# A change to a kernel

A Trainium2 kernel in raw Bass. Each change is traced through the code before it is run; then its result is given, and at the end why.

## The inputs

From the reference program:

~~~python
kernel_name = 'mk_macaron_d1_jaxref_r8_d5aca3'
_drawn_inputs = setup_inputs
def setup_inputs(seed: int=0):
    np.random.seed(seed)
    _w = jnp.asarray
    def _L0_attn_setup():
        import jax, jax.numpy as jnp
        import numpy as np
        EMBED = 128
        HEADS = 16
        HDIM = EMBED // HEADS
        B, S = (4, 512)
        key = jax.random.key(seed)
        ks = jax.random.split(key, 11)
        scale = 1.0 / np.sqrt(EMBED)
        def lin(k):
            return jax.random.uniform(k, (EMBED, EMBED), jnp.float32, -scale, scale)
        def bias(k):
            return jax.random.uniform(k, (EMBED,), jnp.float32, -scale, scale)
        return {'x': jax.random.normal(ks[0], (B, S, EMBED), jnp.float32), 'Wq': lin(ks[1]), 'bq': bias(ks[2]), 'Wk': lin(ks[3]), 'bk': bias(ks[4]), 'Wv': lin(ks[5]), 'bv': bias(ks[6]), 'Wg': lin(ks[7]), 'bg': bias(ks[8]), 'Wo': lin(ks[9]), 'bo': bias(ks[10])}
    _L0_attn_in = _L0_attn_setup()
    def _L0_ffn_setup():
        import jax, jax.numpy as jnp
        import numpy as np
        B, T, D, F, E = (4, 256, 128, 512, 8)
        key = jax.random.key(seed)
        k = jax.random.split(key, 7)
        x = jax.random.normal(k[0], (B, T, D), dtype=jnp.float32)
        wr = jax.random.normal(k[1], (D,), dtype=jnp.float32)
        br = jnp.zeros((), dtype=jnp.float32)
        W1 = jax.random.normal(k[2], (E, D, F), dtype=jnp.float32) * 0.02
        b1 = jnp.zeros((E, F), dtype=jnp.float32)
        W2 = jax.random.normal(k[3], (E, F, D), dtype=jnp.float32) * 0.02
        b2 = jnp.zeros((E, D), dtype=jnp.float32)
        return {'x': x, 'wr': wr, 'br': br, 'W1': W1, 'b1': b1, 'W2': W2, 'b2': b2}
    _L0_ffn_in = _L0_ffn_setup()
    _d = {'L0_attn_x': _L0_attn_in['x'], 'L0_attn_Wq': _L0_attn_in['Wq'], 'L0_attn_bq': _L0_attn_in['bq'], 'L0_attn_Wk': _L0_attn_in['Wk'], 'L0_attn_bk': _L0_attn_in['bk'], 'L0_attn_Wv': _L0_attn_in['Wv'], 'L0_attn_bv': _L0_attn_in['bv'], 'L0_attn_Wg': _L0_attn_in['Wg'], 'L0_attn_bg': _L0_attn_in['bg'], 'L0_attn_Wo': _L0_attn_in['Wo'], 'L0_attn_bo': _L0_attn_in['bo'], 'L0_ffn_wr': _L0_ffn_in['wr'], 'L0_ffn_br': _L0_ffn_in['br'], 'L0_ffn_W1': _L0_ffn_in['W1'], 'L0_ffn_b1': _L0_ffn_in['b1'], 'L0_ffn_W2': _L0_ffn_in['W2'], 'L0_ffn_b2': _L0_ffn_in['b2']}
    _x0 = _d['L0_attn_x']
    _d['L0_attn_x'] = jax.random.normal(jax.random.fold_in(jax.random.key(seed), 1), (8, 256, 128), dtype=_x0.dtype)
    del _x0
    return _d
def setup_inputs(seed=0):
    import zlib
    import numpy as np
    out = dict(_drawn_inputs(seed))
    spreads = {'L0_ffn_b1': (0.0, 0.1), 'L0_ffn_b2': (0.0, 0.1)}
    factors = {'L0_attn_bq': 4.332, 'L0_attn_bk': 3.913, 'L0_attn_bo': 47.369, 'L0_ffn_W1': 2.799}
    for name, (base, spread) in spreads.items():
        noise = np.random.default_rng([zlib.crc32(name.encode()), seed]).standard_normal(out[name].shape)
        drawn = base * np.exp(spread * noise) if base else spread * noise
        out[name] = jnp.asarray(drawn.astype(out[name].dtype))
    for name, factor in factors.items():
        out[name] = (out[name] * factor).astype(out[name].dtype)
    return out
~~~

## The kernel

This version passes the check below. Parts that the changes do not touch are left out, as marked.

~~~python
from contextlib import ExitStack
from itertools import chain, islice, zip_longest
import numpy as np
import concourse.bass as bass
from concourse import mybir
FP32, FP16, BF16 = mybir.dt.float32, mybir.dt.float16, mybir.dt.bfloat16
I32, U32 = mybir.dt.int32, mybir.dt.uint32
ALU = mybir.AluOpType
ACT = mybir.ActivationFunctionType
AX = mybir.AxisListType
P = 128
B, S, D = 8, 256, 128
E, F = 8, 512
TOKENS = B * S
TT = TOKENS // P
FC = F // P
NX = TT - 1
NT = E + NX
HT = 8
PER_BATCH = S // P
PARTS = ((0, 0, TT), (1, 0, HT), (1, HT, TT - PER_BATCH), (1, TT - PER_BATCH, TT))
HEAD = 8
EPS = 1e-5
# ... lines 24 to 30 stand in the diff
RING = STAGED + SPARED
XIN = 15
FIRST_ROWS = 9
YB = 10
# ... lines 35 to 37 left out
def build(nc, x_d, wq_d, bq_d, wk_d, bk_d, wv_d, bv_d, wg_d, bg_d, wo_d, bo_d,
          wr_d, br_d, w1_d, b1_d, w2_d, b2_d, out_d, sorted_d, y_d):
    ctx = ExitStack()
    with ctx:
        def sb(name, shape, dt=FP32):
            return ctx.enter_context(nc.sbuf_tensor(name, shape, dt))
        def ps(name, shape, dt=FP32):
            return ctx.enter_context(nc.psum_tensor(name, shape, dt))
# ... lines 46 to 54 stand in the diff
            + [spare[:, r * BLOCK:(r + 1) * BLOCK] for r in range(SPARED)]
        blocks = sb("blocks", [P, E, BLOCK])
# ... lines 57 to 66 stand in the diff
        ones16, ones32 = sb("ones16", [P, S], BF16), sb("ones32", [P, P])
        headmask = sb("headmask", [P, P])
# ... lines 69 to 82 stand in the diff
        tot, scan, pre, rank = sb("tot", [P, E * TT]), sb("scan", [P, E * TT]), sb("pre", [P, E * TT]), sb("rank", [P, E * TT])
        beyond, newer0, newer, slot0, slot1, slot2, slot3 = (
            sb(n, [P, E * TT]) for n in ("beyond", "newer0", "newer", "slot0", "slot1", "slot2", "slot3"))
# ... lines 86 to 99 left out
        row_no, tile_no, token_no = sb("row_no", [P, P], FP16), sb("tile_no", [P, TT, NT]), sb("token_no", [P, TT])
        row_hot, tile_hot = sb("row_hot", [P, TT, P], FP16), sb("tile_hot", [P, TT, NT], FP16)
        source = sb("source", [P, NT], I32)
        te = sb("te", [P, 2, NX], I32)
# ... lines 104 to 110 stand in the diff
        ke, kk, vv = (pair(k).rearrange("p b (t n) -> p b t n", t=PER_BATCH) for k in (4, 5, 6))
        kvm = sb("kvm", [P, 2, P])
        bank = [ps(f"bank{i}", [P, 512]) for i in range(8)]
        xt_ps = [bank[i][:, 0:P] for i in (0, 1)]
        h_ps = [bank[i][:].rearrange("p (c n) -> p c n", c=FC) for i in (2, 3, 7)]
        y_ps = [bank[i][:, 0:D] for i in (4, 5)]
        r_ps = bank[6][:, 0:2 * E * TT].rearrange("p (a n) -> p a n", a=2)
        b1_ps = bank[7][:, 0:E * FC]
        source_ps = bank[6][:, 2 * E * TT:2 * E * TT + NT]
        nt_ps = bank[0][:, 0:S]
        q_ps, g_ps = bank[1][:, 0:S], bank[7][:, 0:S]
# ... lines 122 to 128 stand in the diff
        FIRST1, FIRST2 = 1, 1 + len(NORM1)
        norm1_of = lambda t: next(g for g, (t0, m) in enumerate(NORM1) if t0 <= t < t0 + m)
        TURNS = B + 2
        HALF_BATCHES = HT // PER_BATCH
        HALF_TURN = HALF_BATCHES + 2
        x_in = [sem(f"x_in{i}") for i in range(GROUPS)]
        y_in = [sem(f"y_in{i}") for i in range(len(NORM1))]
        route_in, b1_in, b2_in, w_in, wa_in = sem("route_in"), sem("b1_in"), sem("b2_in"), [[sem(f"w{i}_in{k}") for k in range(n)] for i, n in ((1, E // 2), (2, E))], sem("wa_in")
        empty_set, filled = sem("empty_set"), sem("filled")
        rows_out, row_hot_ready, source_done, source_ready = sem("rows_out"), sem("row_hot_ready"), sem("source_done"), sem("source_ready")
        consts_done, dve_step, pool_step = sem("consts_done"), sem("dve_step"), sem("pool_step")
        b1_turned, bias_ready, wa_ready = sem("b1_turned"), sem("bias_ready"), sem("wa_ready")
        var_ready, pow_ready, rstd_ready = sem("var_ready"), sem("pow_ready"), sem("rstd_ready")
# ... lines 142 to 148 stand in the diff
        stored = [[sem(f"f{f}_stored{u}") for u in range(YB)] for f in range(2)]
        x1_ready = sem("x1_ready")
        n2_ready, nt_done, nt_copied = sem("n2_ready"), sem("nt_done"), sem("nt_copied")
        q_done, g_done, kv_done = sem("q_done"), sem("g_done"), sem("kv_done")
        qe_ready, q_ready, g_ready = sem("qe_ready"), sem("q_ready"), sem("g_ready")
        kev_ready, k_ready = sem("kev_ready"), sem("k_ready")
        kvh_done, kvm_ready, at_done, gated_ready = sem("kvh_done"), sem("kvm_ready"), sem("at_done"), sem("gated_ready")
        o_done, x2_ready = sem("o_done"), sem("x2_ready")
# ... lines 157 to 160 left out
        def tile_weights(t):
            return blocks[:, t] if t < E else ring[(t - E) % RING]
# ... lines 163 to 166 left out
        def _(sp):
            for i in range(GROUPS):
                sp.dma_start(xres[:, group(i), :], x_v[:, group(i), :]).then_inc(x_in[i], 16)
                if i == 0:
                    sp.dma_start(wrb[:], wr_d.rearrange("(a n) -> a n", a=1).to_broadcast([P, D])).then_inc(route_in, 16)
                    sp.dma_start(brb[:], br_d.to_broadcast([P, 1])).then_inc(route_in, 16)
# ... lines 173 to 182 stand in the diff
                e = sp.value_load(te[0:1, f, x:x + 1], min_val=0, max_val=E - 1)
                sp.dma_start(ring[x % RING], blocks[:, bass.ds(e, 1), :].rearrange("p a w -> p (a w)")
                             ).then_inc(block_ready[x % RING], 16)
            def rows_in(t):
                if t >= XIN:
                    sp.wait_ge(L[1]["xt_done"], t - XIN + 1)
                    sp.wait_ge(stored[1][(t - XIN) % YB], moved(t - XIN, YB))
                sp.dma_start(xin[:, t % XIN, 0:WIDE], sorted_d[1][t * P:(t + 1) * P, :]).then_inc(xin_ready[1][t % XIN], 16)
            for e in range(0, E, 2):
                sp.dma_start(w1[:, e:e + 2, :], w1_d[e:e + 2].rearrange("e p f -> p e f")).then_inc(w_in[0][e // 2], 16)
            sp.dma_start(b1raw[:], b1_d.rearrange("e (c p) -> (e c) p", p=P)).then_inc(b1_in, 16)
            sp.dma_start(b2raw[:].rearrange("p e d -> p (e d)"),
                         b2_d.rearrange("(a e) d -> a (e d)", a=1).to_broadcast([P, E * D])).then_inc(b2_in, 16)
            for e in range(E):
                sp.dma_start(w2[:, e, :].rearrange("p (c d) -> p c d", c=FC),
                             w2_d[e].rearrange("(c p) d -> p c d", p=P)).then_inc(w_in[1][e], 16)
            sp.wait_ge(routed, 1)
            sp.wait_ge(bias_ready, 1)
            for arrived in chain(*w_in):
                sp.wait_ge(arrived, 16)
            sp.wait_ge(xin_ready[0][FIRST_GATHERS - 1], 16)
            for x in range(EARLY):
                weights(0, x)
# ... lines 206 to 212 stand in the diff
            sp.wait_ge(y_in[-1], 16 * NORM1[-1][1])
            sp.dma_start(sorted_d[1].rearrange("(p k) w -> p k w", p=P),
                         empty_row[:].rearrange("p (a w) -> p a w", a=1).to_broadcast([P, NT, WIDE])).then_inc(filled, 16)
            sp.wait_ge(routed, len(PARTS) + 1)
            for x in range(2):
                weights(1, x)
            for p, (f, t0, t1) in enumerate(PARTS):
                if f == 1:
                    sp.wait_ge(dispatched[p], 16 * (t1 - t0))
            for t in range(FIRST_ROWS):
                rows_in(t)
            late = iter(range(FIRST_ROWS, NT))
# ... lines 225 to 230 left out
            for t in range(NT - YB, NT):
                sp.wait_ge(stored[1][t % YB], moved(t, YB))
        @block.gpsimd
        def _(pool):
            n = [0]
            G = nc.gpsimd
            def step(ins):
                n[0] += 1
                ins.then_inc(pool_step, 1)
# ... lines 240 to 246 stand in the diff
            G.memset(before[:], 0.0)
            G.memset(rows[:, :, ID + 1:ROW], 0.0)
            step(G.memset(headmask[:], 1.0))
            G.iota(rows[:].bitcast(I32)[:, :, ID:ID + 1], pattern=[[P, TT]], base=0, channel_multiplier=1)
            small = dict(channel_multiplier=0, allow_small_or_imprecise_dtypes=True)
            G.iota(expert_no[:], pattern=[[1, E], [0, TT]], base=0, **small)
            G.iota(first_slot[:], pattern=[[P, E], [0, TT]], base=0, **small)
            G.iota(extra_base[:], pattern=[[-P, E]], base=P * E - P, **small)
            G.iota(extra_no[:], pattern=[[1, NX], [0, E]], base=0, **small)
            G.iota(row_no[:], pattern=[[1, P]], base=0, **small)
            G.iota(tile_no[:], pattern=[[0, TT], [1, NT]], base=0, **small)
            G.iota(token_no[:], pattern=[[P, TT]], base=1, channel_multiplier=1, allow_small_or_imprecise_dtypes=True)
            G.affine_select(out=ident32[:], in_=ident32[:], compare_op=ALU.not_equal, fill=1.0, base=0,
                            pattern=[[-1, P]], channel_multiplier=1)
            G.affine_select(out=before[:], in_=before[:], compare_op=ALU.is_ge, fill=1.0, base=0,
                            pattern=[[-1, P]], channel_multiplier=1)
            hm = headmask[:].rearrange("p (g n) -> p g n", n=HEAD)
            step(G.affine_select(out=hm, in_=hm, compare_op=ALU.is_ge, fill=0.0, base=0,
                                 pattern=[[-HEAD, P // HEAD], [0, HEAD]], channel_multiplier=1))
            G.affine_select(out=hm, in_=hm, compare_op=ALU.is_ge, fill=0.0, base=HEAD - 1,
                            pattern=[[HEAD, P // HEAD], [0, HEAD]], channel_multiplier=-1).then_inc(consts_done, 1)
# ... lines 268 to 274 stand in the diff
                    pool.wait_ge(L[0]["xt_done"], t - XIN + 1)
                G.indirect_dma_start(
                    xin[:, t % XIN, 0:D], None, y_d,
                    bass.IndirectOffsetOnAxis(ap=source[:, t:t + 1].bitcast(U32), axis=0)).then_inc(xin_ready[0][t % XIN], 16)
            def gather_y(j):
                G.indirect_dma_start(
                    yin[:, j, :], None, sorted_d[0],
                    bass.IndirectOffsetOnAxis(ap=pos[:, j:j + 1].bitcast(U32), axis=0)).then_inc(y_in[norm1_of(j)], 16)
            def dispatch(p, first=0, last=TT):
                f, t0, t1 = PARTS[p]
                pool.wait_ge(filled, 16)
                pool.wait_ge(routed, p + 1)
                for j in range(t0 + first, min(t0 + last, t1)):
# ... lines 288 to 301 stand in the diff
            for t in range(NT):
                gather_rows(t)
            for t in range(NT - YB, NT):
                pool.wait_ge(stored[0][t % YB], moved(t, YB))
# ... lines 306 to 311 left out
            root(FIRST2)
            dispatch(1, 0, 2)
            root(FIRST2 + 1)
            dispatch(1, 2, 3)
            root(FIRST2 + 2)
# ... lines 317 to 319 left out
            for t in range(NT):
                collect(t)
        @block.scalar
        def _(act):
            A = nc.scalar
            def rows_normal(f, b):
                for j in range(PER_BATCH * b, PER_BATCH * (b + 1)):
                    ins = A.activation(rows[:, j, 0:D], xres[:, j, :], ACT.Identity, bias=shift[2 * f][:, j:j + 1],
                                       scale=rstd[2 * f][:, j:j + 1])
                ins.then_inc(row_ready, 1)
            def rows_to_memory(g):
                act.wait_ge(row_ready, (g + 1) * GT // PER_BATCH)
                act.dma_start(y_d.rearrange("(t p) d -> p t d", p=P)[:, group(g), :], rows[:, group(g), 0:D]).then_inc(rows_out, 16)
# ... lines 333 to 338 left out
            def ffn(f):
                s = L[f]
                def copy_turned(t):
                    act.wait_ge(s["xt_done"], t + 1)
                    if t >= 3:
                        act.wait_ge(s["h_done"], t - 2)
                    A.activation(xt[:, t % 3], xt_ps[t % 2], ACT.Copy).then_inc(s["xt_copied"], 1)
                def hidden(t):
                    w = tile_weights(t)
                    act.wait_ge(s["h_done"], t + 1)
                    if t >= 3:
                        act.wait_ge(s["y_done"], t - 2)
                    for c in range(FC):
                        ins = A.activation(hid[:, t % 3, c, :], h_ps[t % 3][:, c, :], ACT.Relu, bias=w[:, B1 + c:B1 + c + 1])
                    ins.then_inc(s["act_relu"], 1)
# ... lines 354 to 365 left out
            def attention_rows(b):
                act.wait_ge(rstd_ready, FIRST1 + 1 + norm1_of(PER_BATCH * b))
                for j in range(PER_BATCH * b, PER_BATCH * (b + 1)):
                    ins = A.activation(norm[:, j, :], xres[:, j, :], ACT.Identity, bias=shift[1][:, j:j + 1],
                                       scale=rstd[1][:, j:j + 1])
                ins.then_inc(n2_ready, 1)
# ... lines 372 to 381 left out
            for i in range(TURNS):
                k = i % 2
                if i < B:
# ... lines 385 to 387 left out
                    A.activation(qe[:, k], q_ps, ACT.Exp, bias=minus_one[:, 0:1]).then_inc(qe_ready, 1)
# ... lines 389 to 397 left out
                    A.activation(gt[:, k], g_ps, ACT.Tanh, bias=bgh[:, 0:1], scale=0.5).then_inc(g_ready, 1)
# ... lines 399 to 402 left out
                if i == HALF_TURN + 1:
                    act.wait_ge(rstd_ready, FIRST2 + 1)
# ... lines 405 to 408 left out
            for p, t0, t1 in ((p, t0, t1) for p, (f, t0, t1) in enumerate(PARTS) if p >= 2):
                act.wait_ge(rstd_ready, FIRST2 + p)
# ... lines 411 to 414 left out
        def _(pe):
            MM, T = nc.tensor.matmul, nc.tensor.transpose
# ... lines 417 to 419 left out
            def rank_tokens(p):
# ... lines 421 to 423 left out
                MM(r_ps[:, 0, 0:n], before[:], onehot[:, 0:n], start=True, stop=True).then_inc(ranked, 1)
            def find_sources():
                for j in range(TT):
                    pe.wait_ge(row_hot_ready, j + 1)
                    ins = MM(source_ps, row_hot[:, j, :], tile_hot[:, j, :], start=(j == 0), stop=(j == TT - 1))
                ins.then_inc(source_done, 1)
            def ffn(f):
                s = L[f]
                def turn(t):
                    pe.wait_ge(xin_ready[f][t % XIN], moved(t, XIN))
                    if t >= 2:
                        pe.wait_ge(s["xt_copied"], t - 1)
                    T(xt_ps[t % 2], xin[:, t % XIN, 0:D], ident32[:]).then_inc(s["xt_done"], 1)
                def hidden_ready(t):
                    pe.wait_ge(s["act_relu" if on_act(t) else "dve_relu"], t // 2 + 1)
                def first(t):
                    w = tile_weights(t)
                    pe.wait_ge(s["xt_copied"], t + 1)
# ... lines 442 to 449 left out
                    for c in range(FC):
                        ins = MM(h_ps[t % 3][:, c, :], w[:, W1 + c * P:W1 + (c + 1) * P], xt[:, t % 3], start=True, stop=True)
                    ins.then_inc(s["h_done"], 1)
                def second(t):
                    w = tile_weights(t)
# ... lines 455 to 457 left out
                    if t >= 2:
                        pe.wait_ge(s["y_evac"], t - 1)
                    for c in range(FC):
                        ins = MM(y_ps[t % 2], hid[:, t % 3, c, :], w[:, W2 + c * D:W2 + (c + 1) * D],
                                 start=(c == 0), stop=(c == FC - 1))
                    ins.then_inc(s["y_done"], 1)
# ... lines 464 to 467 left out
                for t in range(NT):
                    if t + AHEAD + 1 < NT:
                        turn(t + AHEAD + 1)
                    if t + AHEAD < NT:
# ... lines 472 to 476 left out
            T(b1_ps, b1raw[:], ident32[0:E * FC, 0:E * FC]).then_inc(b1_turned, 1)
            find_sources()
            ffn(0)
            def turn_batch(b):
# ... lines 481 to 483 left out
                for j in range(PER_BATCH):
                    ins = T(nt_ps[:, j * P:(j + 1) * P], norm[:, PER_BATCH * b + j, :], ident32[:])
                ins.then_inc(nt_done, 1)
# ... lines 487 to 493 stand in the diff
                if b >= 1:
# ... lines 495 to 501 stand in the diff
            def project_g(b):
                if b >= 1:
                    pe.wait_ge(g_ready, b)
                MM(g_ps, wa[:, 1, :], nt_sb[:, b % 2], start=True, stop=True).then_inc(g_done, 1)
            def keys_values(b):
# ... lines 507 to 510 left out
                for j in range(PER_BATCH):
                    ins = MM(kvh_ps, kk[:, k, j, :], vv[:, k, j, :], start=(j == 0), stop=(j == PER_BATCH - 1))
                ins.then_inc(kvh_done, 1)
            def attend(b):
# ... lines 515 to 519 left out
                MM(at_ps, kvm[:, k], qt[:, k], start=True, stop=True).then_inc(at_done, 1)
            def project_out(b):
                k = b % 2
                pe.wait_ge(gated_ready, b + 1)
                if b >= 1:
                    pe.wait_ge(x2_ready, b)
                MM(o_ps.rearrange("p t n -> p (t n)"), ones16[:, 0:P], bias_out[:], start=True, stop=False)
                for j in range(PER_BATCH):
                    ins = MM(o_ps[:, j, :], gat[:, k, j * P:(j + 1) * P], wo[:], start=False, stop=j == PER_BATCH - 1)
                ins.then_inc(o_done, 1)
# ... lines 530 to 532 left out
            pe.wait_ge(wa_ready, 1)
# ... lines 534 to 554 left out
        def _(dve):
            n = [0]
            V = nc.vector
            def step(ins):
                n[0] += 1
                ins.then_inc(dve_step, 1)
                dve.wait_ge(dve_step, n[0])
            def signal(ins):
                n[0] += 1
                ins.then_inc(dve_step, 1)
                return n[0]
            def tile_stats(ln, t, m):
                for j in range(t, t + m):
                    ins = V.bn_stats(stats[ln][:, j, :], xres[:, j, :])
                return ins
            def tile_dots(t, m):
                for j in range(t, t + m):
                    ins = V.tensor_tensor_reduce(out=norm[:, j, :], in0=xres[:, j, :], in1=wrb[:], scale=1.0,
                                                 scalar=0.0, op0=ALU.mult, op1=ALU.add, accum_out=dots[:, j:j + 1])
                return ins
            def aggregate(ln, t, m):
# ... lines 576 to 598 stand in the diff
                                       ).then_inc(rstd_ready, 1)
                yield
            def inverse_root(k, pieces=1):
                for _ in inverse_root_levels(k, pieces):
# ... lines 603 to 606 left out
            def spread(a, p):
                return a.rearrange("p (e o) -> p e o", o=1).to_broadcast([P, E, PARTS[p][2] - PARTS[p][1]])
            def raw_key(p):
                f, t0, t1 = PARTS[p]
                v = slice(t0, t1)
                return V.scalar_tensor_tensor(key[:, v], mv[2 * f][:, v, 0], wrsum[:, 0:1], dots[:, v], ALU.mult, ALU.subtract)
            def route_experts(p):
                f, t0, t1 = PARTS[p]
                v, m = slice(t0, t1), t1 - t0
                n = signal(V.tensor_tensor(rgt[:, v], key[:, v], rstd[2 * f][:, v], ALU.mult))
                yield
                dve.wait_ge(dve_step, n)
                V.tensor_scalar(rki[:, v], rgt[:, v], -1.0, brb[:, 0:1], ALU.mult, ALU.add)
                n = signal(V.tensor_scalar(rk[:, v], rgt[:, v], -1.0, brb[:, 0:1], ALU.mult, ALU.add))
# ... lines 621 to 631 left out
                V.tensor_tensor(by_expert(onehot, p), rex[:, v].rearrange("p (a t) -> p a t", a=1).to_broadcast([P, E, m]),
                                expert_no[:, :, 0:m], ALU.is_equal).then_inc(onehot_ready, 1)
                yield
            def route_first(p):
# ... lines 636 to 638 left out
                V.tensor_tensor_scan(scan[:, 0:n], ones32[:, 0:n], r_ps[:, 1, 0:n], 0.0, ALU.mult, ALU.add)
# ... lines 640 to 647 left out
                V.tensor_tensor(by_expert(rank, p), by_expert(pre, p), by_expert(pre, p)[:, :, 0:1].to_broadcast([P, E, m]),
# ... lines 649 to 653 left out
                k = signal(V.tensor_tensor_scan(extra_end[p][:], ones32[:, 0:E], extra[p][:], 0.0, ALU.mult, ALU.add))
# ... lines 655 to 694 left out
            def route_next(p):
# ... lines 696 to 736 left out
                k = signal(V.tensor_tensor(by_expert(newer, p), by_expert(newer0, p), spread(adj[p][:], p), ALU.mult))
# ... lines 738 to 743 left out
                k = signal(V.tensor_tensor(slot3[:, 0:n], slot2[:, 0:n], onehot[:, 0:n], ALU.mult))
# ... lines 745 to 752 left out
                k = signal(V.tensor_tensor(past[p][:], extra_no[:],
                                           added_end[:].rearrange("p (a e) -> p a e", a=1).to_broadcast([P, NX, E]), ALU.is_ge))
# ... lines 755 to 765 left out
            def run(levels):
                for _ in levels:
                    pass
            def first_half_routing():
                yield from inverse_root_levels(FIRST2)
                dve.wait_ge(rstd_ready, FIRST2 + 1)
# ... lines 772 to 774 left out
            def second_part_routing():
                yield from inverse_root_levels(FIRST2 + 1)
                dve.wait_ge(rstd_ready, FIRST2 + 2)
# ... lines 778 to 780 left out
            def slot_sources():
                dve.wait_ge(routed, 1)
                step(V.tensor_scalar(tile_of[:], pos[:], 7, None, ALU.logical_shift_right))
                V.scalar_tensor_tensor(row_of[:], tile_of[:], -float(P), posf[:], ALU.mult, ALU.add)
                step(V.tensor_tensor(tile_hot[:], tile_of[:].rearrange("p (t o) -> p t o", o=1).to_broadcast([P, TT, NT]),
                                     tile_no[:], ALU.is_equal))
                for j in range(TT):
                    V.tensor_scalar(row_hot[:, j, :], row_no[:], row_of[:, j:j + 1], token_no[:, j:j + 1],
                                    ALU.is_equal, ALU.mult).then_inc(row_hot_ready, 1)
                dve.wait_ge(source_done, 1)
                V.tensor_scalar(source[:], source_ps, -1.0, 0.0, ALU.add, ALU.max).then_inc(source_ready, 1)
            def expert_biases():
                dve.wait_ge(b1_turned, 1)
                V.tensor_copy(blocks[:, :, B1:B1 + FC], b1_ps.rearrange("p (e c) -> p e c", e=E))
                dve.wait_ge(b2_in, 16)
# ... lines 796 to 805 stand in the diff
                yield
                dve.wait_ge(dve_step, n)
                n = signal(V.tensor_tensor(bias_rows[:], bias_rows[:], bias_hi[:], ALU.subtract))
                V.tensor_scalar(bias_sel[:], bias_hi[:], ident32[:, 0:1], None, ALU.mult)
                yield
                dve.wait_ge(dve_step, n)
                n = signal(V.tensor_copy(bias_mid[:], bias_rows[:]))
                yield
                dve.wait_ge(dve_step, n)
                V.tensor_tensor(bias_rows[:], bias_rows[:], bias_mid[:], ALU.subtract)
# ... lines 816 to 839 stand in the diff
                def hidden(t):
                    w = tile_weights(t)
                    dve.wait_ge(s["h_done"], t + 1)
                    if t >= 3:
                        dve.wait_ge(s["y_done"], t - 2)
                    for c in range(FC):
                        ins = V.tensor_scalar(hid[:, t % 3, c, :], h_ps[t % 3][:, c, :], w[:, B1 + c:B1 + c + 1], 0.0,
                                              ALU.add, ALU.max)
                    ins.then_inc(s["dve_relu"], 1)
                def output(t):
                    u = t % YB
# ... lines 851 to 862 stand in the diff
                        hidden(t)
                for t in range(NT):
                    if t >= 1:
                        output(t - 1)
                    if f == 1 and t >= NT - 4:
                        add_x2(t - 1)
                    if t + AHEAD < NT and not on_act(t + AHEAD):
# ... lines 870 to 878 stand in the diff
                dve.wait_ge(x_in[i], 16)
                ins = tile_stats(0, GT * i, GT)
            step(ins)
            variance(0, 0, TT)
# ... lines 883 to 888 stand in the diff
            dve.wait_ge(consts_done, 1)
            run(route_experts(0))
# ... lines 891 to 899 left out
            def norm1_levels(g):
                for _ in zip_longest(inverse_root_levels(FIRST1 + g), input_levels(g + 1) if g + 1 < B else ()):
# ... lines 902 to 907 left out
            def levels(k):
                for _ in range(k):
                    next(side, None)
            for i in range(TURNS):
                b, c, d = i - 1, i - 2, i - 3
                if 0 <= d < B - 2:
                    if d >= 1 and d != HALF_BATCHES:
                        dve.wait_ge(dve_step, stats_of)
# ... lines 916 to 926 stand in the diff
                    dve.wait_ge(qe_ready, i + 1)
                    if i >= 2:
                        dve.wait_ge(at_done, i - 1)
                    V.scalar_tensor_tensor(qt[:, k], qe[:, k], 1.0, q_ps, ALU.min, ALU.max).then_inc(q_ready, 1)
# ... lines 931 to 933 left out
                if 0 <= b < B:
# ... lines 935 to 938 left out
                    V.tensor_tensor(kvm[:, k], kvh_ps, headmask[:], ALU.mult).then_inc(kvm_ready, 1)
                levels(slots[1])
# ... lines 941 to 947 stand in the diff
                if i < B:
                    k = i % 2
# ... lines 950 to 955 left out
                if 0 <= b < B:
# ... lines 957 to 961 left out
                    V.scalar_tensor_tensor(gat[:, k], gt[:, k], 1.0, at_ps, ALU.add, ALU.mult).then_inc(gated_ready, 1)
                if i == TURNS - 2:
# ... lines 964 to 973 stand in the diff
                    run(side)
                levels(slots[4])
# ... lines 976 to 984 stand in the diff
            run(route_experts(3))
            run(route_next(3))
# ... lines 987 to 991 left out
def kernel(**inputs):
# ... lines 993 to 1002 left out
    out = nc.dram_tensor("out", (B, S, D), FP32, kind="ExternalOutput").ap()
    sorted_rows = [nc.dram_tensor(f"sorted{f}", (NT * P, WIDTH[f]), FP32, kind="Internal").ap() for f in range(2)]
    y = nc.dram_tensor("y", (TOKENS, D), FP32, kind="Internal").ap()
# ... lines 1006 to 1008 left out
~~~

## The check

Each version is built for the chip and then run in the instruction-level simulator with its race detector on. The run must end, and the outputs must be finite and agree with the reference within bounds. A version can fail by a data race, a semaphore race, a deadlock, NaN or inf, wrong values, a read of memory that it has not written, or a refusal by the build. The simulator fills memory that was never written with NaN and refuses most reads of bytes that still belong to an earlier tile.

## Change 1, to the kernel above

~~~diff
--- before.py
+++ after.py
@@ -24,7 +24,9 @@
 GROUPS = 4
 GT = TT // GROUPS
 ID, ROW, WIDE = D, D + 4, D + 4 + D
-WIDTH = (D, WIDE)
+DOT = D + 1
+PADDED = WIDE + 4
+WIDTH = (D + 4, WIDE)
 W1, W2, B1, B2, BLOCK = 0, F, 2 * F, 2 * F + FC, 2 * F + FC + D
 STAGED = 2 * E * F // BLOCK
 SPARED = 7 * TT * D // 2 // BLOCK
@@ -46,9 +48,9 @@
         def sem(name):
             return ctx.enter_context(nc.semaphore(name))
         norm = sb("norm", [P, TT, D])
-        yin = sb("yin", [P, TT, D])
-        rows = sb("rows", [P, TT, WIDE])
-        xres = rows[:, :, ROW:WIDE]
+        yin = sb("yin", [P, TT, WIDTH[0]])
+        rows = sb("rows", [P, TT, PADDED])
+        xres, xdot, dots = rows[:, :, ROW:WIDE], rows[:, :, ROW:ROW + DOT], rows[:, :, ROW + D]
         stage = sb("stage", [P, 2 * E * F])
         spare = sb("spare", [P, 28 * S])
         ring = [stage[:, r * BLOCK:(r + 1) * BLOCK] for r in range(STAGED)] \
@@ -57,10 +59,11 @@
         w1, w2 = blocks[:, :, W1:W1 + F], blocks[:, :, W2:W2 + F]
         b1raw, b2raw = sb("b1raw", [E * FC, P]), sb("b2raw", [P, E, D])
         wa = sb("wa", [P, 4, D])
-        wo, bgh = sb("wo", [P, D]), sb("bgh", [P, 1])
-        bias_rows, bias_hi, bias_mid = sb("bias_rows", [P, 4, D]), sb("bias_hi", [P, 4, D], BF16), sb("bias_mid", [P, 4, D], BF16)
-        bias_sel, bias_parts = sb("bias_sel", [P, 4, D]), sb("bias_parts", [P, 5, D], BF16)
-        bias_out = bias_parts[:, 3:5, :].rearrange("p a n -> p (a n)")
+        wo, bgh = sb("wo", [P, DOT]), sb("bgh", [P, 1])
+        BIASES = 3 * D + DOT
+        bias_rows, bias_hi, bias_mid = sb("bias_rows", [P, BIASES]), sb("bias_hi", [P, BIASES], BF16), sb("bias_mid", [P, BIASES], BF16)
+        bias_sel, bias_parts = sb("bias_sel", [P, BIASES]), sb("bias_parts", [P, BIASES + DOT], BF16)
+        bias_out = bias_parts[:, 3 * D:BIASES + DOT]
         wrb, brb, wrsum = sb("wrb", [P, D]), sb("brb", [P, 1]), sb("wrsum", [P, 1])
         ident32 = sb("ident32", [P, P])
         before = sb("before", [P, P], BF16)
@@ -69,14 +72,13 @@
         expert_no, first_slot = sb("expert_no", [P, E, TT]), sb("first_slot", [P, E, TT])
         extra_base = sb("extra_base", [P, E])
         extra_no = sb("extra_no", [P, NX, E])
-        minus_half, minus_one = sb("minus_half", [P, TT]), sb("minus_one", [P, 1])
+        minus_one = sb("minus_one", [P, 1])
         empty_row = sb("empty_row", [P, WIDE])
         stats = [sb(f"stats{k}", [P, TT, 6]) for k in range(3)]
         mv = [sb(f"mv{k}", [P, TT, 2]) for k in range(3)]
-        var, varh = [sb(f"var{k}", [P, TT]) for k in range(3)], [sb(f"varh{k}", [P, TT]) for k in range(3)]
+        varh = [sb(f"varh{k}", [P, TT]) for k in range(3)]
         rs0, rsq = [sb(f"rs0{k}", [P, TT]) for k in range(3)], [sb(f"rsq{k}", [P, TT]) for k in range(3)]
         rstd, shift = [sb(f"rstd{k}", [P, TT]) for k in range(3)], [sb(f"shift{k}", [P, TT]) for k in range(3)]
-        dots = sb("dots", [P, TT])
         key, rk, rki, rgt = sb("key", [P, TT]), sb("rk", [P, TT]), sb("rki", [P, TT], I32), sb("rgt", [P, TT])
         rfl, rex = sb("rfl", [P, TT], I32), sb("rex", [P, TT], I32)
         onehot = sb("onehot", [P, E * TT], BF16)
@@ -104,7 +106,7 @@
         xin = sb("xin", [P, XIN, WIDE])
         xt = sb("xt", [P, 3, P])
         hid = sb("hid", [P, 3, FC, P])
-        ybuf = sb("ybuf", [P, YB, D])
+        ybuf = sb("ybuf", [P, YB, WIDTH[0]])
         nt_sb = sb("nt_sb", [P, 2, S])
         pair = lambda k: spare[:, 2 * S * k:2 * S * (k + 1)].rearrange("p (b n) -> p b n", b=2)
         qe, qt, gt, gat = (pair(k) for k in range(4))
@@ -122,7 +124,7 @@
         kv_ps = bank[2][:].rearrange("p (t a n) -> p t a n", t=PER_BATCH, a=2)
         kvh_ps = bank[3][:, 0:P]
         at_ps = bank[4][:, 0:S]
-        o_ps = bank[5][:, 0:S].rearrange("p (t n) -> p t n", t=PER_BATCH)
+        o_ps = bank[5][:, 0:PER_BATCH * DOT].rearrange("p (t n) -> p t n", t=PER_BATCH)
         NORM1 = [(t, PER_BATCH) for t in range(0, TT, PER_BATCH)]
         ROOTS = [(0, 0, TT)] + [(1, t, m) for t, m in NORM1] \
             + [(2, 0, HT), (2, HT, TT - PER_BATCH - HT), (2, TT - PER_BATCH, PER_BATCH)]
@@ -142,7 +144,7 @@
         row_ready = sem("row_ready")
         dispatched = [sem(f"dispatched{p}") for p in range(len(PARTS))]
         onehot_ready, ranked, routed = sem("onehot_ready"), sem("ranked"), sem("routed")
-        L = [{n: sem(f"f{f}_{n}") for n in ("xt_done", "xt_copied", "h_done", "act_relu", "dve_relu", "y_done", "y_evac", "y_added")}
+        L = [{n: sem(f"f{f}_{n}") for n in ("xt_done", "xt_copied", "h_done", "act_relu", "dve_relu", "y_done", "y_evac", "y_dotted", "y_added")}
              for f in range(2)]
         xin_ready = [[sem(f"xin{f}_ready{u}") for u in range(XIN)] for f in range(2)]
         block_ready = [sem(f"block_ready{u}") for u in range(RING)]
@@ -173,10 +175,10 @@
             def attention_loads():
                 for i, w in enumerate((wq_d, wg_d, wk_d, wv_d)):
                     sp.dma_start(wa[:, i, :], w).then_inc(wa_in, 16)
-                sp.dma_start(wo[:], wo_d).then_inc(wa_in, 16)
+                sp.dma_start(wo[:, 0:D], wo_d).then_inc(wa_in, 16)
                 sp.dma_start(bgh[:], bg_d.rearrange("(n a) -> n a", a=1)).then_inc(wa_in, 16)
                 for i, b in enumerate((bq_d, bk_d, bv_d, bo_d)):
-                    sp.dma_start(bias_rows[:, i, :], b.rearrange("(a n) -> a n", a=1).to_broadcast([P, D])).then_inc(wa_in, 16)
+                    sp.dma_start(bias_rows[:, D * i:D * i + D], b.rearrange("(a n) -> a n", a=1).to_broadcast([P, D])).then_inc(wa_in, 16)
             def weights(f, x):
                 if x >= RING:
                     sp.wait_ge(L[f]["y_evac"], E + x - RING + 1)
@@ -206,7 +208,7 @@
             attention_loads()
             late = iter(range(EARLY, NX))
             for t in range(NT):
-                sp.wait_ge(L[0]["y_evac"], t + 1)
+                sp.wait_ge(L[0]["y_dotted"], t + 1)
                 sp.dma_start(sorted_d[0][t * P:(t + 1) * P, :], ybuf[:, t % YB, :]).then_inc(stored[0][t % YB], 16)
                 for x in islice(late, 0 if t % 4 == 3 else 1):
                     weights(0, x)
@@ -240,7 +242,6 @@
                 pool.wait_ge(pool_step, n[0])
             step(G.memset(empty_row[:], 0.0))
             G.memset(empty_row[:].bitcast(I32)[:, ID:ID + 1], TOKENS).then_inc(empty_set, 1)
-            G.memset(minus_half[:], -0.5)
             G.memset(ident32[:], 0.0)
             G.memset(ones16[:], 1.0)
             G.memset(ones32[:], 1.0)
@@ -268,7 +269,7 @@
             def root(k):
                 ln, t, m = ROOTS[k]
                 pool.wait_ge(var_ready, k + 1)
-                G.tensor_tensor(rs0[ln][:, t:t + m], var[ln][:, t:t + m], minus_half[:, t:t + m], ALU.pow
+                G.tensor_scalar(rs0[ln][:, t:t + m], mv[ln][:, t:t + m, 1], EPS, -0.5, ALU.add, ALU.pow
                                 ).then_inc(pow_ready, 1)
             def gather_rows(t):
                 if t >= XIN:
@@ -288,14 +289,14 @@
                     pool.wait_ge(row_ready, B * f + j // PER_BATCH + 1)
                     G.indirect_dma_start(
                         sorted_d[f], bass.IndirectOffsetOnAxis(ap=pos1[:, j:j + 1].bitcast(U32), axis=0),
-                        rows[:, j, :], None).then_inc(dispatched[p], 16)
+                        rows[:, j, 0:WIDE], None).then_inc(dispatched[p], 16)
             def collect(t):
                 u = t % YB
                 pool.wait_ge(L[1]["y_added"], t + 1)
                 G.indirect_dma_start(
                     out_d.rearrange("b s d -> (b s) d"),
                     bass.IndirectOffsetOnAxis(ap=xin[:, t % XIN, ID:ID + 1].bitcast(U32), axis=0),
-                    ybuf[:, u, :], None, bounds_check=TOKENS - 1, oob_is_err=False).then_inc(stored[1][u], 16)
+                    ybuf[:, u, 0:D], None, bounds_check=TOKENS - 1, oob_is_err=False).then_inc(stored[1][u], 16)
             root(0)
             pool.wait_ge(source_ready, 1)
             pool.wait_ge(rows_out, 16 * GROUPS)
@@ -487,7 +488,7 @@
             def project_q(b):
                 if b >= 1:
                     pe.wait_ge(q_ready, b)
-                MM(q_ps, bias_parts[:, 0, :], ones16[:], start=True, stop=False)
+                MM(q_ps, bias_parts[:, 0:D], ones16[:], start=True, stop=False)
                 pe.wait_ge(nt_copied, b + 1)
                 MM(q_ps, wa[:, 0, :], nt_sb[:, b % 2], start=False, stop=True).then_inc(q_done, 1)
             def project_kv(b):
@@ -495,7 +496,7 @@
                     pe.wait_ge(k_ready, b)
                 for j in range(PER_BATCH):
                     kv = kv_ps[:, j].rearrange("p a n -> p (a n)")
-                    MM(kv, ones16[:, 0:P], bias_parts[:, 1:3, :].rearrange("p a n -> p (a n)"), start=True, stop=False)
+                    MM(kv, ones16[:, 0:P], bias_parts[:, D:3 * D], start=True, stop=False)
                     ins = MM(kv, nt_sb[:, b % 2, j * P:(j + 1) * P], wa[:, 2:4, :].rearrange("p a n -> p (a n)"),
                              start=False, stop=True)
                 ins.then_inc(kv_done, 1)
@@ -576,23 +577,19 @@
                 for j in range(t, t + m):
                     ins = V.bn_aggr(mv[ln][:, j, :], stats[ln][:, j, :])
                 return ins
-            def add_eps(ln, t, m):
-                V.tensor_scalar(var[ln][:, t:t + m], mv[ln][:, t:t + m, 1], EPS, None, ALU.add).then_inc(var_ready, 1)
-                V.tensor_scalar(varh[ln][:, t:t + m], mv[ln][:, t:t + m, 1], EPS, -0.5, ALU.add, ALU.mult)
             def variance(ln, t, m):
-                step(aggregate(ln, t, m))
-                add_eps(ln, t, m)
+                aggregate(ln, t, m).then_inc(var_ready, 1)
             def inverse_root_levels(k, pieces=1):
                 ln, t, _ = ROOTS[k]
                 v = slice(t, t + sum(m for _, _, m in ROOTS[k:k + pieces]))
                 dve.wait_ge(pow_ready, k + pieces)
-                n = signal(V.tensor_tensor(rsq[ln][:, v], rs0[ln][:, v], rs0[ln][:, v], ALU.mult))
-                yield
-                dve.wait_ge(dve_step, n)
-                n = signal(V.tensor_tensor(varh[ln][:, v], rsq[ln][:, v], varh[ln][:, v], ALU.mult))
-                yield
-                dve.wait_ge(dve_step, n)
-                n = signal(V.scalar_tensor_tensor(rstd[ln][:, v], varh[ln][:, v], 1.5, rs0[ln][:, v], ALU.add, ALU.mult))
+                n = signal(V.scalar_tensor_tensor(varh[ln][:, v], mv[ln][:, v, 1], EPS, rs0[ln][:, v], ALU.add, ALU.mult))
+                yield
+                dve.wait_ge(dve_step, n)
+                n = signal(V.scalar_tensor_tensor(rsq[ln][:, v], varh[ln][:, v], -0.5, rs0[ln][:, v], ALU.mult, ALU.mult))
+                yield
+                dve.wait_ge(dve_step, n)
+                n = signal(V.scalar_tensor_tensor(rstd[ln][:, v], rsq[ln][:, v], 1.5, rs0[ln][:, v], ALU.add, ALU.mult))
                 yield
                 dve.wait_ge(dve_step, n)
                 V.scalar_tensor_tensor(shift[ln][:, v], mv[ln][:, v, 0], -1.0, rstd[ln][:, v], ALU.mult, ALU.mult
@@ -796,10 +793,16 @@
                 V.tensor_scalar(blocks[:, :, B2:B2 + D], b2raw[:], 0.5, None, ALU.mult).then_inc(bias_ready, 1)
             def attention_weights():
                 dve.wait_ge(wa_in, 16 * 10)
-                V.tensor_scalar(wo[:], wo[:], 0.5, None, ALU.mult)
+                n = signal(V.tensor_scalar(wo[:, 0:D], wo[:, 0:D], 0.5, None, ALU.mult))
                 V.tensor_scalar(bgh[:], bgh[:], 0.5, None, ALU.mult)
                 V.memset(minus_one[:], -1.0)
-                n = signal(V.tensor_scalar(bias_rows[:, 0:2, :], bias_rows[:, 0:2, :], 1.0, None, ALU.add))
+                V.tensor_tensor_reduce(out=norm[:, 1, :], in0=bias_rows[:, 3 * D:4 * D], in1=wrb[:], scale=1.0, scalar=0.0,
+                                       op0=ALU.mult, op1=ALU.add, accum_out=bias_rows[:, 4 * D:4 * D + 1])
+                yield
+                dve.wait_ge(dve_step, n)
+                V.tensor_tensor_reduce(out=norm[:, 2, :], in0=wo[:, 0:D], in1=wrb[:], scale=1.0, scalar=0.0,
+                                       op0=ALU.mult, op1=ALU.add, accum_out=wo[:, D:DOT])
+                n = signal(V.tensor_scalar(bias_rows[:, 0:2 * D], bias_rows[:, 0:2 * D], 1.0, None, ALU.add))
                 yield
                 dve.wait_ge(dve_step, n)
                 n = signal(V.tensor_copy(bias_hi[:], bias_rows[:]))
@@ -816,24 +819,21 @@
                 n = signal(V.scalar_tensor_tensor(bias_sel[:], bias_mid[:], ident32[:, 1:2], bias_sel[:], ALU.mult, ALU.add))
                 yield
                 dve.wait_ge(dve_step, n)
-                V.scalar_tensor_tensor(bias_parts[:, 0:4, :], bias_rows[:], ident32[:, 2:3], bias_sel[:], ALU.mult, ALU.add)
-                V.scalar_tensor_tensor(bias_parts[:, 4, :], bias_rows[:, 3, :], ident32[:, 2:3], bias_sel[:, 3, :], ALU.mult, ALU.add
-                                       ).then_inc(wa_ready, 1)
+                V.scalar_tensor_tensor(bias_parts[:, 0:BIASES], bias_rows[:], ident32[:, 2:3], bias_sel[:], ALU.mult, ALU.add)
+                V.scalar_tensor_tensor(bias_parts[:, BIASES:BIASES + DOT], bias_rows[:, 3 * D:BIASES], ident32[:, 2:3],
+                                       bias_sel[:, 3 * D:BIASES], ALU.mult, ALU.add).then_inc(wa_ready, 1)
                 yield
             def input_levels(g):
                 t, m = NORM1[g]
                 dve.wait_ge(y_in[g], 16 * m)
-                V.tensor_tensor(xres[:, t:t + m, :], xres[:, t:t + m, :], yin[:, t:t + m, :], ALU.add
+                V.tensor_tensor(xdot[:, t:t + m, :], xdot[:, t:t + m, :], yin[:, t:t + m, 0:DOT], ALU.add
                                 ).then_inc(x1_ready, 1)
                 yield
                 dve.wait_ge(x1_ready, g + 1)
                 n = signal(tile_stats(1, t, m))
                 yield
                 dve.wait_ge(dve_step, n)
-                n = signal(aggregate(1, t, m))
-                yield
-                dve.wait_ge(dve_step, n)
-                add_eps(1, t, m)
+                variance(1, t, m)
                 yield
             def ffn(f):
                 s = L[f]
@@ -851,12 +851,16 @@
                     dve.wait_ge(s["y_done"], t + 1)
                     if t >= YB:
                         dve.wait_ge(stored[f][u], moved(t - YB, YB))
-                    V.scalar_tensor_tensor(ybuf[:, u, :], y_ps[t % 2], 0.5, tile_weights(t)[:, B2:B2 + D],
+                    V.scalar_tensor_tensor(ybuf[:, u, 0:D], y_ps[t % 2], 0.5, tile_weights(t)[:, B2:B2 + D],
                                            ALU.mult, ALU.add).then_inc(s["y_evac"], 1)
+                def dot_y(t):
+                    dve.wait_ge(s["y_evac"], t + 1)
+                    V.tensor_tensor_reduce(out=norm[:, 0, :], in0=ybuf[:, t % YB, 0:D], in1=wrb[:], scale=1.0, scalar=0.0,
+                                           op0=ALU.mult, op1=ALU.add, accum_out=ybuf[:, t % YB, D:DOT]).then_inc(s["y_dotted"], 1)
                 def add_x2(t):
                     dve.wait_ge(s["y_evac"], t + 1)
                     dve.wait_ge(xin_ready[f][t % XIN], moved(t, XIN))
-                    V.tensor_tensor(ybuf[:, t % YB, :], ybuf[:, t % YB, :], xin[:, t % XIN, ROW:WIDE], ALU.add
+                    V.tensor_tensor(ybuf[:, t % YB, 0:D], ybuf[:, t % YB, 0:D], xin[:, t % XIN, ROW:WIDE], ALU.add
                                     ).then_inc(s["y_added"], 1)
                 for t in range(AHEAD):
                     if not on_act(t):
@@ -870,9 +874,13 @@
                         hidden(t + AHEAD)
                     if f == 1 and 1 <= t < NT - 4:
                         add_x2(t - 1)
+                    if f == 0 and t >= 1:
+                        dot_y(t - 1)
                     if f == 0 and t >= 12:
                         next(prepared, None)
                 output(NT - 1)
+                if f == 0:
+                    dot_y(NT - 1)
                 if f == 1:
                     add_x2(NT - 1)
             for i in range(GROUPS):
@@ -883,6 +891,7 @@
             dve.wait_ge(route_in, 32)
             V.tensor_reduce(wrsum[:], wrb[:], AX.X, ALU.add)
             step(tile_dots(0, TT))
+            dve.wait_ge(var_ready, 1)
             raw_key(0)
             inverse_root(0)
             dve.wait_ge(rstd_ready, 1)
@@ -916,11 +925,10 @@
                         aggregate(2, PER_BATCH * (d - 1), PER_BATCH)
                     dve.wait_ge(x2_ready, d + 1)
                     stats_of = signal(tile_stats(2, PER_BATCH * d, PER_BATCH))
-                    ins = tile_dots(PER_BATCH * d, PER_BATCH)
                     if i == HALF_TURN:
                         dve.wait_ge(dve_step, stats_of)
-                        step(aggregate(2, PER_BATCH * d, PER_BATCH))
-                        add_eps(2, 0, HT)
+                        variance(2, PER_BATCH * d, PER_BATCH)
+                        dve.wait_ge(var_ready, FIRST2 + 1)
                         raw_key(1)
                 if i < B:
                     k = i % 2
@@ -941,7 +949,7 @@
                 if 0 <= c < B:
                     v = slice(PER_BATCH * c, PER_BATCH * (c + 1))
                     dve.wait_ge(o_done, c + 1)
-                    V.tensor_tensor(xres[:, v, :], o_ps, xres[:, v, :], ALU.add).then_inc(x2_ready, 1)
+                    V.tensor_tensor(xdot[:, v, :], o_ps, xdot[:, v, :], ALU.add).then_inc(x2_ready, 1)
                 if i == HALF_TURN:
                     side = first_half_routing()
                 levels(slots[2])
@@ -964,10 +972,9 @@
                     run(side)
                     dve.wait_ge(x2_ready, B - 1)
                     stats_of = signal(tile_stats(2, PER_BATCH * (d + 1), PER_BATCH))
-                    tile_dots(PER_BATCH * (d + 1), PER_BATCH)
                     dve.wait_ge(dve_step, stats_of)
-                    step(aggregate(2, PER_BATCH * d, 2 * PER_BATCH))
-                    add_eps(2, HT, TT - PER_BATCH - HT)
+                    variance(2, PER_BATCH * d, 2 * PER_BATCH)
+                    dve.wait_ge(var_ready, FIRST2 + 2)
                     raw_key(2)
                     side = second_part_routing()
                 if i in SIDE:
@@ -976,9 +983,8 @@
             dve.wait_ge(x2_ready, B)
             step(tile_stats(2, TT - PER_BATCH, PER_BATCH))
             variance(2, TT - PER_BATCH, PER_BATCH)
-            dots_of = signal(tile_dots(TT - PER_BATCH, PER_BATCH))
             run(side)
-            dve.wait_ge(dve_step, dots_of)
+            dve.wait_ge(var_ready, FIRST2 + 3)
             raw_key(3)
             inverse_root(FIRST2 + 2)
             dve.wait_ge(rstd_ready, FIRST2 + 3)
~~~

### Trace

1. Hunks in order.
- Constants: DOT=129, PADDED=264, WIDTH[0] goes from 128 to 132.
- Buffers: `yin` is 132 wide and `rows` 264. `dots` becomes column ROW+D=260 of `rows`, and `xdot` is columns 132:261.
- `wo` is 129 wide. The bias buffers are flat with BIASES=513, and `bias_parts` is 642 wide.
- `minus_half`, `var` and the old `dots` are gone. `ybuf` is [P,10,132]. `o_ps` is 2×129 in bank 5.
- Semaphore `y_dotted` is new, and the f=0 stores wait on it.
- Pool: `root` is a `tensor_scalar` with pow. `dispatch` sends `rows[:, j, 0:WIDE]`, and `collect` reads `ybuf[:, u, 0:D]`.
- PE: flat bias slices.
- DVE: `variance` signals `var_ready` from `bn_aggr`, and the Newton step is reordered. `attention_weights` adds two reductions, and `dot_y` is new. The x1 and x2 adds cover 129 columns. Later `tile_dots` calls are removed, and `raw_key` waits on `var_ready`.

2. Is the root arithmetic unchanged? rs0=(v+eps)^-0.5, varh=(v+eps)·rs0, rsq=-0.5·varh·rs0, rstd=(rsq+1.5)·rs0. This is the same Newton step. The Pool operands `mv` and `rs0` lie in SBUF, so its lack of PSUM access does not matter. Each dependent DVE step waits on `dve_step`, and `pow_ready` follows `var_ready`.

3. `var_ready` counts: `variance(0,0,TT)` gives 1, and eight `input_levels` bring it to 9. The half turn gives 10, the second part 11, and the last 12. FIRST2 is 9, so the waits for 10, 11 and 12 match, as do the `root(k)` waits for k+1. At HALF_TURN=6, d=3: `aggregate` covers tiles 4 and 5, then `variance` covers 6 and 7. Tiles 0 to 3 came earlier on the same queue, which the Trainium skill's PSUM page calls strict FIFO. At i=8, d=5: tiles 8 and 9 were aggregated before, and `variance(2,10,4)` covers 10 to 13. The counts are consistent.

4. Are the router dots still right without `tile_dots`? Column 260 first gets x·wr from `tile_dots(0, TT)`, followed by `step`. `input_levels` adds `yin[:, t:t + m, 0:DOT]`, whose column 128 is y·wr. The attention output adds its own column 128 from `wo[:, D:DOT]` and the bias. Dot products are linear, so the column follows the residual. `raw_key(1)` needs tiles 0 to 7 and has `x2_ready`≥4. `raw_key(2)` needs 8 to 13 and has ≥7. `raw_key(3)` has ≥8. The values differ from before only by rounding.

5. `attention_weights`: `wo` is scaled and signalled, and that count is waited for before its reduction. The bias reduction reads `bias_rows[:, 384:512]` and writes column 512. The count before `tensor_copy(bias_hi...)` belongs to a later DVE instruction on the strict FIFO queue, so it covers both reductions. The scratch `norm[:, 1]` and `norm[:, 2]` is overwritten by ACT only after `rstd_ready`, much later on the same DVE queue. The extra yield raises the nexts from 6 to 7. The loop makes 11 for t=12 to 22; what else `prepared` holds is in left-out lines.

6. Bias matmul: `bias_out` spans 384:642, which is 258 columns. `o_ps` is 258 fp32, 1032 bytes, inside the 2048-byte bank. The bias matmul has start=True over all 258 columns, then j=0 and j=1 accumulate at 0:129 and 129:258. `wo[:]` supplies 129 columns. Query bias 0:128 and key/value bias 128:384 are the former blocks.

7. `dot_y`, first trip t=1: `output(0)` makes `y_evac` 1, then `dot_y(0)` waits for 1, writes `ybuf[:, 0, 128]`, and `y_dotted` is 1. Middle, t=11: `output(10)` waits for the store of tile 0 in slot 0, then `dot_y(10)` follows. Last: `output(22)`, then `dot_y(22)` makes 23, which SP needs for its last store. SP waits t+1 each time, so no cycle exists. Consecutive writes of `norm[:, 0]` are separated by the next `y_evac` wait, whose increment is issued after the earlier reduction. ACT's write to it is behind the stores, the gathers and `rstd_ready`. `weights` still waits on `y_evac`, which is enough because `dot_y` reads `ybuf` and `wrb`, not the block.

8. Who writes every byte that the f=0 store reads? The store is `sp.dma_start(sorted_d[0][t * P:(t + 1) * P, :], ybuf[:, t % YB, :])`, columns 0:132. `output` writes `ybuf[:, u, 0:D]`, 0:128. `dot_y` writes `D:DOT`, column 128 alone. Columns 129, 130 and 131 have no writer in any printed line. For t=0, slot 0, 12 bytes per partition are never written; the other nine slots are alike. No printed memset names `ybuf`. In the earlier version `output` covered all 128 columns, so no initialisation was needed. Left-out lines cannot be inspected, but the printed Pool preamble fills pads only for `rows`.

9. Does slot reuse or a narrower DMA remove this? `ybuf` is its own `sb` allocation, not a view of `stage` or `spare`. The slice is the full last dimension and the DRAM row is 132 wide, so the DMA does read the pad. `gather_y` then carries it into `yin[:, j, :]`; the arithmetic uses only `0:DOT`, so the output would stay finite. The fault is the read itself. By contrast, `G.memset(rows[:, :, ID + 1:ROW], 0.0)` fills a `rows` pad that is moved by DMA and never computed on.

10. Other wide reads: `rows[:, j, 0:WIDE]` stops before columns 260:264, so the new tail of `rows` is not sent. `collect` and `add_x2` use 0:D. `rows_in` reads `sorted_d[1]`, filled from `empty_row`. All are covered.

11. Space: `yin` +256 bytes, `rows` +256, `ybuf` +160, minus 320 for removed tiles, and a few for biases. The growth is small.

12. Weighing: order, counts, shapes and algebra hold. The one open access is the first f=0 store, which reads columns 129:132 of `ybuf` with no visible writer, on every schedule. The forecast is a refusal or report of never-written memory at that DMA. The doubt is whether a pure copy of unused pad is judged so; if it is not, the version should pass.

Verdict before the run: it reads memory that it has not written, or goes out of bounds (chance of passing: 36 in 100).

### Result

The version was refused by the build.

~~~text
AssertionError: tensor_scalar on nc.gpsimd: op0=add and op1=pow must each be one of bypass, add, subtract, mult, max, min, is_equal, is_gt, is_ge, is_le, is_lt, the Pool engine's TENSOR_SCALAR op set (neuron-cc: NCC_IXCG966 "Instruction engine check failed (Pool)"; a bit-vector op pair is a Vector-engine-only form there, NCC_IBIR766). not_equal and the bit-vector ops run on nc.vector.tensor_scalar; divide, pow, mod and abs_max on neither engine's tensor_scalar
  line 1012, in kernel: build(nc, *args, out, sorted_rows, y)
  line 235, in build: @block.gpsimd
  line 300, in _: root(0)
  line 272, in root: G.tensor_scalar(rs0[ln][:, t:t + m], mv[ln][:, t:t + m, 1], EPS, -0.5, ALU.add, ALU.pow
~~~

## Trying a fix

The build refuses the Pool instruction at line 272, `G.tensor_scalar(rs0[ln][:, t:t + m], mv[ln][:, t:t + m, 1], EPS, -0.5, ALU.add, ALU.pow`, reached from `root(0)` at line 300. The message lists `add` among the operations of the Pool engine's `tensor_scalar` and says that `pow` is on neither engine's. The change folded the addition of `EPS` and the power into one instruction; before it, `tensor_tensor` took the power against `minus_half`. A repair has to keep the legal addition on Pool, order its result before the power, and give the power a tensor exponent again. This leaves `mv` as the direct input, without `var` or `add_eps`. Trace step 8's unwritten columns 129:132 of `ybuf` would come next, so they are zeroed too.

~~~diff
--- before.py
+++ after.py
@@ -73,5 +73,5 @@
         extra_base = sb("extra_base", [P, E])
         extra_no = sb("extra_no", [P, NX, E])
-        minus_one = sb("minus_one", [P, 1])
+        minus_half, minus_one = sb("minus_half", [P, TT]), sb("minus_one", [P, 1])
         empty_row = sb("empty_row", [P, WIDE])
         stats = [sb(f"stats{k}", [P, TT, 6]) for k in range(3)]
@@ -243,4 +243,6 @@
             step(G.memset(empty_row[:], 0.0))
             G.memset(empty_row[:].bitcast(I32)[:, ID:ID + 1], TOKENS).then_inc(empty_set, 1)
+            G.memset(minus_half[:], -0.5)
+            G.memset(ybuf[:, :, DOT:WIDTH[0]], 0.0)
             G.memset(ident32[:], 0.0)
             G.memset(ones16[:], 1.0)
@@ -270,5 +272,6 @@
                 ln, t, m = ROOTS[k]
                 pool.wait_ge(var_ready, k + 1)
-                G.tensor_scalar(rs0[ln][:, t:t + m], mv[ln][:, t:t + m, 1], EPS, -0.5, ALU.add, ALU.pow
+                step(G.tensor_scalar(rs0[ln][:, t:t + m], mv[ln][:, t:t + m, 1], EPS, None, ALU.add))
+                G.tensor_tensor(rs0[ln][:, t:t + m], rs0[ln][:, t:t + m], minus_half[:, t:t + m], ALU.pow
                                 ).then_inc(pow_ready, 1)
             def gather_rows(t):
~~~

The addition is in the permitted set, and the power returns to the form that built before. `step` orders the two writes of `rs0`, and `pow_ready` still rises once per root. The pad memset precedes `consts_done`, which DVE waits for before `y_dotted` releases the stores. `minus_half` costs 64 bytes per partition again. The remaining risk is a fault later in the build or run, such as the count of levels in `prepared`; passing is more likely than not. Chance of passing: 77 in 100.

The patched version passed the check.

The pass confirms that Pool's `tensor_scalar` takes `add` and its `tensor_tensor` still takes `pow`; for the check, the fault is cured. "would come next" in the cause is unproven: the repair of the root was not run without the pad memset. "has to keep the legal addition on Pool" is too strict: before the change `add_eps` added `EPS` on the Vector engine, and that built. Given up are the one-instruction root and the removal of `minus_half`; each root now holds a `step` wait. No other printed Pool line needs this mend. The patched version was not run on a chip.

## Why change 1 failed

The deciding rule is the builder's, and the message itself states it: an ALU op is judged per instruction and per engine, and both ops of a Pool `tensor_scalar` are tested. The build stops while it traces the Pool block, at the first call of `root`; no semaphore or data value plays a part. Before the change the exponent was a tensor and `EPS` was added on the Vector engine, so Pool never had `pow` in that instruction.

On a chip. The build refuses this version, so no program exists and nothing reaches a chip.

The trace in hindsight. Step 2 left out the deciding check. It said "The Pool operands `mv` and `rs0` lie in SBUF, so its lack of PSUM access does not matter", and checked memory and algebra. It never asked whether the new instruction takes the op. The diff showed the change of instruction, and the old form spent a whole buffer and a memset on a constant exponent, which was a visible reason to question the immediate form.

Steps 8, 9 and 12 put first the store that reads columns 129 to 131 of `ybuf`. Their count is right: `output` writes 0:128, `dot_y` writes 128, and no printed line of the failing version writes the rest. The build refusal precedes it in any case, so the forecast of step 12 is wrong: the fault is not at that DMA. Its words "if it is not, the version should pass" are false as well, because the build refuses the version however the pad is judged. Step 9's "The fault is the read itself" names a fault that no printed run shows.

The `var_ready` counts of step 3, the widths of step 6 and the sizes of step 11 recount correctly.

To carry over. When a change moves an ALU op to another instruction or another engine, as here from `tensor_tensor` to `tensor_scalar` on Pool, check each op of the new instruction against the op set of that instruction on that engine, and not only the operands' memory and the algebra. An op accepted in one instruction, here `pow`, may be refused in the other.
